# A change to a kernel

A Trainium2 kernel in raw Bass. Each change is traced through the code before it is run; then its result is given, and at the end why.

## The inputs

The reference program's inputs, by name, type and shape:

~~~text
dense_ctx: float32 [512, 16]
ids: int32 [512, 64]
tbl_0: float32 [1000, 16]
tbl_1: float32 [1250, 16]
tbl_2: float32 [125000, 16]
tbl_3: float32 [1000, 16]
tbl_4: float32 [12500, 16]
tbl_5: float32 [125000, 16]
tbl_6: float32 [1250, 16]
tbl_7: float32 [125000, 16]
tbl_8: float32 [125000, 16]
tbl_9: float32 [125000, 16]
tbl_10: float32 [12500, 16]
tbl_11: float32 [1000, 16]
tbl_12: float32 [125000, 16]
tbl_13: float32 [125000, 16]
tbl_14: float32 [125000, 16]
tbl_15: float32 [1000, 16]
tbl_16: float32 [12500, 16]
tbl_17: float32 [125000, 16]
tbl_18: float32 [1250, 16]
tbl_19: float32 [1250, 16]
tbl_20: float32 [1250, 16]
tbl_21: float32 [125000, 16]
tbl_22: float32 [1000, 16]
tbl_23: float32 [125000, 16]
tbl_24: float32 [125000, 16]
tbl_25: float32 [1250, 16]
tbl_26: float32 [125000, 16]
tbl_27: float32 [1250, 16]
tbl_28: float32 [1250, 16]
tbl_29: float32 [12500, 16]
tbl_30: float32 [12500, 16]
tbl_31: float32 [12500, 16]
tbl_32: float32 [12500, 16]
tbl_33: float32 [125000, 16]
tbl_34: float32 [12500, 16]
tbl_35: float32 [12500, 16]
tbl_36: float32 [1000, 16]
tbl_37: float32 [1250, 16]
tbl_38: float32 [1000, 16]
tbl_39: float32 [12500, 16]
tbl_40: float32 [1000, 16]
tbl_41: float32 [1250, 16]
tbl_42: float32 [1250, 16]
tbl_43: float32 [1000, 16]
tbl_44: float32 [1250, 16]
tbl_45: float32 [1250, 16]
tbl_46: float32 [12500, 16]
tbl_47: float32 [12500, 16]
tbl_48: float32 [1250, 16]
tbl_49: float32 [1000, 16]
tbl_50: float32 [1000, 16]
tbl_51: float32 [12500, 16]
tbl_52: float32 [12500, 16]
tbl_53: float32 [1000, 16]
tbl_54: float32 [1000, 16]
tbl_55: float32 [1000, 16]
tbl_56: float32 [1000, 16]
tbl_57: float32 [1250, 16]
tbl_58: float32 [1000, 16]
tbl_59: float32 [1000, 16]
tbl_60: float32 [1250, 16]
tbl_61: float32 [1250, 16]
tbl_62: float32 [1250, 16]
tbl_63: float32 [1250, 16]
W_top1: float32 [400, 512]
b_top1: float32 [512]
W_top2: float32 [512, 256]
b_top2: float32 [256]
W_top3: float32 [256, 1]
L0_rec_W0: float32 [128, 4096]
L0_rec_b0: float32 [128]
L0_rec_W1: float32 [128, 8192]
L0_rec_b1: float32 [128]
L0_rec_W2: float32 [128, 8192]
L0_rec_b2: float32 [128]
~~~

## The kernel

This version passes the check below. Parts that the changes do not touch are left out, as marked.

~~~python
from contextlib import ExitStack
import numpy as np
import concourse.bass as bass
from concourse import mybir
F32 = mybir.dt.float32
F32R = mybir.dt.float32r
I32 = mybir.dt.int32
ALU = mybir.AluOpType
ACT = mybir.ActivationFunctionType
AX = mybir.AxisListType
P = 128
BATCH, FIELDS, EMBED, HID, DENSE = 512, 64, 16, 128, 16
COLS = 512
CHUNK_B = COLS // EMBED
CHUNKS = BATCH // CHUNK_B
HALF_B = CHUNK_B // 2
SHIFTS = 8
PAIR_SHIFTS = 4
QUAD = 4
# ... lines 20 to 22 left out
TILE_B = HALF_ROWS // EMBED
HALVES, BANK_BLOCKS = 2, BLOCKS // 2
GRAM_BANKS = 2
X0_ROWS = 3 * FIELDS
X1_ROWS = HID + SHIFTS
L2_GROUPS = SHIFTS * SHIFTS // QUAD // QUAD
GROUPS = 1 + L2_GROUPS
ALL_GROUPS = CHUNKS * GROUPS
SPLIT_UNITS = 3
L1_SPLIT = 2 * QUAD
L2_SPLIT = L2_GROUPS * SPLIT_UNITS * QUAD
SPLIT_TILES = L1_SPLIT + L2_SPLIT
L1_PLAIN, L2_PLAIN = 2 * QUAD, L2_GROUPS * QUAD
# ... lines 36 to 41 stand in the diff
W2_PART = 16
F_BLOCK = 8
HALF_BLOCKS = FIELDS // F_BLOCK
GRAM_BLOCKS = 2 * HALF_BLOCKS
PLAIN_BLOCKS = W2_PART // F_BLOCK
# ... lines 47 to 52 stand in the diff
def is_plain(k):
    return k % HALF_BLOCKS < PLAIN_BLOCKS
def splits_before(k):
    return sum(not is_plain(n) for n in range(k))
class Chunk:
    def __init__(self, n, r):
        self.n, self.r = n, r
        self.par = r % 2
    def plus(self, k):
        return Chunk(self.n, self.r + k)
    def is_(self, number):
        return isinstance(self.n, int) and 2 * self.n + self.r == number
    def count(self, per_chunk, more=0):
        if isinstance(self.n, int):
            return per_chunk * (2 * self.n + self.r) + more
        return self.n * (2 * per_chunk) + (per_chunk * self.r + more)
    def turn(self, per_turn, more=0):
        if isinstance(self.n, int):
            return per_turn * (self.n + self.r // 2) + more
        return self.n * per_turn + (per_turn * (self.r // 2) + more)
class Group:
    def __init__(self, chunk, j, k=None):
        self.chunk, self.j, self.k = chunk, j, k
        self.is_first = chunk.is_(0) and j == -1
        self.has_layer1 = not chunk.is_(CHUNKS - 1)
        self.is_layer1 = self.layer1_at(0)
    def count(self, per_group, more=0):
        return self.chunk.count(GROUPS * per_group, per_group * (1 + self.j) + more)
    def layer1_at(self, back):
        j = self.j - back
        return j in (-1, 0) if self.chunk.is_(0) else self.has_layer1 and j == 2
    def before(self):
        if self.chunk.is_(0):
            return 1 + self.j, min(1 + self.j, 2)
        return 1 + self.j, 1 + (self.has_layer1 and self.j > 2)
    def units(self, more=0):
        groups, layer1 = self.before()
        return self.chunk.count(2 * GROUPS - 1, 2 * groups - layer1 + more)
    def unit_slot(self, pos):
        groups, layer1 = self.before()
        return (2 * groups - layer1 + pos // 3) % UNIT_SLOTS
    def float_slot(self, pos):
        groups, layer1 = self.before()
        return (groups + layer1 + pos // 3) % FLOAT_SLOTS
    def unit_freed(self, pos):
        past = [(0, 1)] if pos == 3 else []
        for back in range(1, 4):
            past += [(back, 1)] if self.layer1_at(back) else [(back, 3), (back, 1)]
        back, at = past[UNIT_SLOTS - 1]
        return self.freed(back, at)
    def float_freed(self, pos):
        past = [(0, 0)] if pos == 3 else []
        for back in range(1, 4):
            past += [(back, 3), (back, 0)] if self.layer1_at(back) else [(back, 0)]
        back, at = past[FLOAT_SLOTS - 1]
        return self.freed(back, at)
    def freed(self, back, at):
        if self.chunk.is_(0) and self.j - back < -1:
            return None
        return self.count(QUAD, at + 1 - QUAD * back)
    def copies(self, more=0):
        return self.chunk.count(COPIES, PAIR_SHIFTS + self.k + more)
# ... lines 115 to 121 stand in the diff
    if c.is_(1):
        return Group(c.plus(-1), 0, 0)
    return Group(c.plus(-1), 2, 4)
def layer2_group(c, i):
    if c.is_(0):
        return Group(c, i + 1, PAIR_SHIFTS + 2 * i)
# ... lines 128 to 134 stand in the diff
    with ExitStack() as ctx:
        def sb(name, shape, dt=F32):
            return ctx.enter_context(nc.sbuf_tensor(name, shape, dt))
        def ps(name, shape):
            return ctx.enter_context(nc.psum_tensor(name, shape, F32))
        def sem(name):
            return ctx.enter_context(nc.semaphore(name))
# ... lines 142 to 145 left out
        rows = sb("rows", [P, CHUNKS * HALF_B], I32)
        rows_chunk = sb("rows_chunk", [P, 2, HALF_B], I32)
# ... lines 148 to 152 left out
        w_hi = sb("w_hi", [P, SPLIT_TILES, HID], F32R)
        w_lo, w_whole = sb_twice("w_lo", "w_whole", [P, SPLIT_TILES, HID])
# ... lines 155 to 159 left out
        emb = sb("emb", [P, 2, HALF_B * EMBED])
        x0_shift = sb("x0_shift", [P, 2, SHIFTS, COLS])
        land = sb("land", [P, LAND_SLOTS, COLS])
# ... lines 163 to 165 left out
        z_sq = sb("z_sq", [FIELDS, COLS])
        x1 = sb("x1", [P, COLS])
        x2 = sb("x2", [P, COLS])
        x2t = sb("x2t", [P, COLS])
# ... lines 170 to 172 left out
        work = gram[:, :, :].rearrange("p f b -> p (f b)")
# ... lines 174 to 179 left out
        wt1_sb, wt1d_sb = x0_shift[:, 0, 0:3, :], x0_shift[0:DENSE, 0, 3, :]
        dense_sb = emb[0:DENSE, :, :].rearrange("p a n -> p (a n)")
        w2_first = x0_shift[:, 0, 4:8, :].rearrange("p k (t o) -> p (k t) o", o=HID)
        w2_parts = [w2_first] + [w_whole[:, k * W2_PART:(k + 1) * W2_PART, :] for k in range(3)]
        def gram_view(b):
            return b.rearrange("p q (h n) -> p (q h) n", h=CHUNKS // QUAD).rearrange("p c (f b) -> p c f b", f=F_BLOCK)
        gram_buffers = [gram_view(b) for b in (z_float[:, 0], z_float[:, 1], z[:, HALVES_SLOT], x0_shift[:, 1, 0:QUAD], x0_shift[:, 1, QUAD:])]
        GRAM_BUFFERS = len(gram_buffers)
        gram_hi, gram_lo = ([gram_view(b[:, slot]) for slot in range(UNIT_SLOTS)] for b in (z_hi, z_lo))
        GRAM_SLOTS = len(gram_hi)
        wt2_sb = land[:, 0:2, :].rearrange("p a (h n) -> p (a h) n", h=2)
        h1, h2, y_sb = z_float[:, 0], z_float[:, 1], z_sq[0:1, :]
        acc1 = ps("acc1", [P, COLS])
        acc2 = ps("acc2", [P, COLS])
        operand = [ps("operand_even", [P, COLS]), ps("operand_odd", [P, COLS])]
        z_ps = ps("z_ps", [P, 2, COLS])
        turn_gram_ps = ps("turn_gram_ps", [P, COLS])
# ... lines 197 to 205 stand in the diff
        w2_rounded, w2_split = sem("w2_rounded"), sem("w2_split")
        gram_rounded, gram_split = sem("gram_rounded"), sem("gram_split")
        w_rounded, w_split = sem("w_rounded"), sem("w_split")
        w0_staged = sem("w0_staged")
        rows_step, rows_ready, rows_free, rows_copied, gather_begun = (
            sem(s) for s in ("rows_step", "rows_ready", "rows_free", "rows_copied", "gather_begun"))
        w0_summed = sem("w0_summed")
        gathered = [sem("gathered_even"), sem("gathered_odd")]
        x0_stored = [sem("x0_stored_even"), sem("x0_stored_odd")]
        x0_loaded = [sem("x0_loaded_even"), sem("x0_loaded_odd")]
        x0_rest_loaded = [sem("x0_rest_loaded_even"), sem("x0_rest_loaded_odd")]
        x1_stored, gram_stored = sem("x1_stored"), sem("gram_stored")
        landed = [sem(f"landed_{s}") for s in range(LAND_SLOTS)]
        copied, squared = sem("copied"), sem("squared")
        formed = sem("formed")
        halves_formed = sem("halves_formed")
        rounded = sem("rounded")
        halves_rounded = sem("halves_rounded")
        subtracted = sem("subtracted")
        halves_split = sem("halves_split")
        used = sem("used")
        half_used = sem("half_used")
        x2_turned, x0_turned, gram_done = (sem(s) for s in ("x2_turned", "x0_turned", "gram_done"))
        x1_ready, x2_ready, x2t_ready, gram_staged = (sem(s) for s in ("x1_ready", "x2_ready", "x2t_ready", "gram_staged"))
        sum1_ready, sum2_ready, sum3_ready, block_ready = (sem(s) for s in ("sum1_ready", "sum2_ready", "sum3_ready", "block_ready"))
        bias3_ready = sem("bias3_ready")
        gram_loaded = [sem(f"gram_loaded_{s}") for s in range(GRAM_BUFFERS)]
        gram_used, sp_passed = sem("gram_used"), sem("sp_passed")
        top1_done, top2_done, top3_done = sem("top1_done"), sem("top2_done"), sem("top3_done")
        h1_ready, h2_ready, y_ready, y_stored = sem("h1_ready"), sem("h2_ready"), sem("y_ready"), sem("y_stored")
        block = ctx.enter_context(nc.Block())
        @block.sync
        def _(sp):
            def at(*offsets):
                return [x if isinstance(x, int) else sp.compute_val(x) for x in offsets]
            def wait_all(*waits):
                for s, value in [(s, at(value)[0]) for s, value in waits]:
                    sp.wait_ge(s, value)
                sp.sem_inc(sp_passed, 1)
# ... lines 245 to 253 stand in the diff
            sp.dma_start(w1_sb[:, :, :], w1).then_inc(w1_in, 16)
            def store_x0(c):
                offsets = at(*(c.count(X0_ROWS * COLS, s * (COLS // 2)) for s in range(2)))
                wait_all((gathered[c.par], c.turn(16 * HALF_B, 16 * HALF_B)))
                for s in range(2):
                    src = emb[s * FIELDS:(s + 1) * FIELDS, c.par, :].rearrange("p (r n) -> p r n", r=1)
                    dst = bass.AP(x0_scratch.tensor, offsets[s],
                                  [[COLS, FIELDS], [FIELDS * COLS, 3], [1, COLS // 2]])
                    sp.dma_start(dst, src.to_broadcast([FIELDS, 3, COLS // 2])).then_inc(x0_stored[c.par], 16)
            def load_copies(c, first, end, loaded, *waits):
                offset, = at(c.count(X0_ROWS * COLS, first * SHIFTS * COLS))
                wait_all(*waits)
                sp.dma_start(x0_shift[:, c.par, first:end], bass.AP(
# ... lines 267 to 278 stand in the diff
                else:
                    load_copies(c, 0, 1, x0_rest_loaded,
                                (x0_turned, c.count(1, -1)))
            def load_pair(c, m):
# ... lines 283 to 291 stand in the diff
                for half in range(2):
                    sp.dma_start(land[half * FIELDS:(half + 1) * FIELDS, slot, :], bass.AP(
                        x0_scratch.tensor, offsets[half], [[COLS, FIELDS], [1, COLS]])).then_inc(landed[slot], 16)
            def store_x1(c):
                offsets = at(c.count(X1_ROWS * COLS), c.count(X1_ROWS * COLS, HID * COLS))
                wait_all((x1_ready, c.count(1, 1)))
                for offset, n in zip(offsets, (HID, SHIFTS)):
                    sp.dma_start(bass.AP(x1_scratch.tensor, offset, [[COLS, n], [1, COLS]]),
                                 x1[0:n, :]).then_inc(x1_stored, 16)
# ... lines 301 to 307 stand in the diff
                sp.dma_start(land[:, g.land_slot(n), :], bass.AP(
                    x1_scratch.tensor, offset, [[COLS, P], [1, COLS]])).then_inc(landed[g.land_slot(n)], LANDED)
            def store_gram(c, half):
                offset, = at(c.count(2 * F_BLOCK * HALF_B, half * F_BLOCK * HALF_B))
                wait_all((gram_staged, c.count(BLOCKS, 2 * half + 2)))
                sp.dma_start(bass.AP(gram_scratch.tensor, offset,
                                     [[2 * CHUNKS * FIELDS * HALF_B, HID], [2 * CHUNKS * F_BLOCK * HALF_B, HALF_BLOCKS],
                                      [1, F_BLOCK * HALF_B]]),
                             gram[:, :, :].rearrange("p (k f) b -> p k (f b)", f=F_BLOCK)).then_inc(gram_stored, 16)
            def round_(c, near_end=False):
                prev, nxt = c.plus(-1), c.plus(1)
                load_x0(nxt)
                load_x0_rest(nxt)
                load_pair(nxt, 0)
                load_pair(nxt, 1)
                load_x0_base(nxt)
                if not c.is_(1):
                    store_gram(c.plus(-2), 1)
                load_pair(nxt, 2)
                load_pair(nxt, 3)
                for i in range(4, SHIFTS):
                    load_shift(c, i)
                store_gram(prev, 0)
                store_x1(nxt)
                for i in range(LAND_SLOTS):
                    load_shift(nxt, i)
                load_shift(nxt, 3)
                if not near_end:
# ... lines 336 to 356 stand in the diff
            for t, s in ((bt1_sb[:, :], bt1), (bt2_sb[:, :], bt2), (wt3_sb[:, :], wt3)):
                sp.dma_start(t, s).then_inc(top_in, 16)
            for i in range(5, SHIFTS):
                load_shift(c0, i)
            for i in range(4):
                load_shift(c1, i)
            store_x0(c0.plus(2))
            round_(c1)
# ... lines 365 to 368 left out
            round_(end.plus(-1), near_end=True)
            for par in range(2):
                sp.wait_ge(x0_stored[par], 16 * CHUNKS)
            sp.dma_start(dense_sb, dense).then_inc(top_in, 16)
            sp.wait_ge(halves_formed, Group(end.plus(-1), 4).count(2, 2))
            sp.wait_ge(x0_turned, CHUNKS - 1)
            sp.dma_start(wt1_sb, wt1).then_inc(top_in, 16)
            sp.dma_start(wt1d_sb, wt1d).then_inc(top_in, 16)
            sp.dma_start(w2_parts[0], w2[:, 0:W2_PART, :]).then_inc(w2_in[0], 16)
# ... lines 378 to 390 left out
            def load_w2(part, groups_used, units_used=0):
                sp.wait_ge(used, Group(end, groups_used).count(4, units_used))
                sp.dma_start(w2_parts[part], w2[:, part * W2_PART:(part + 1) * W2_PART, :]).then_inc(w2_in[part], 16)
# ... lines 394 to 401 left out
            sp.wait_ge(copied, CHUNKS * COPIES)
            sp.dma_start(wt2_sb, wt2).then_inc(wt2_in, 16)
            sp.wait_ge(gram_stored, 2 * 16 * (CHUNKS - 2))
            sp.wait_ge(used, QUAD * ALL_GROUPS)
# ... lines 406 to 425 left out
        def _(pool):
# ... lines 427 to 429 left out
            def gather(c, js):
                for j in js:
# ... lines 432 to 434 left out
                    ).then_inc(gathered[c.par], 16)
            def low_part(g, pos):
                slot = g.unit_slot(pos)
# ... lines 438 to 463 left out
        def _(dve):
            dve.wait_ge(ids_in, 32)
            for part, cols in enumerate((slice(0, 2 * HALF_B), slice(2 * HALF_B, CHUNKS * HALF_B))):
# ... lines 467 to 473 left out
                dve.tensor_scalar(rows[:, cols], ids_tmp[:, cols], info_sb[:, 2:3], None, ALU.add).then_inc(rows_ready, 1)
            w0_flat = w0_sb[:, :, :].rearrange("p t o -> p (t o)")
            for k in range(L1_PIECES):
                dve.wait_ge(w0_staged, k + 1)
                dve.tensor_tensor(stage[k], piece(w_whole, k), stage[k], ALU.add).then_inc(w0_summed, 1)
            for k, cols in enumerate(PLAIN_PIECES):
# ... lines 480 to 491 stand in the diff
                is_float = pos == 0 or pos == 3 and g.is_layer1
                freed = g.float_freed(pos) if is_float else g.unit_freed(pos)
                if freed is not None:
                    dve.wait_ge(used, freed)
                out = z_float[:, g.float_slot(pos)] if is_float else z[:, g.unit_slot(pos)]
                dve.tensor_tensor(out, *times(bank, QUAD, x0_tiles), ALU.mult).then_inc(formed, 1)
            def form_half(g, half, bank, x0_tiles):
                if not g.is_first or half:
                    dve.wait_ge(halves_split, g.count(2, half))
                dve.tensor_tensor(z_ps[:, :, :], *times(bank, 2, x0_tiles), ALU.mult).then_inc(halves_formed, 1)
            def split_half(g, half):
                dve.wait_ge(halves_rounded, g.count(2, half + 1))
                tiles = slice(2 * half, 2 * half + 2)
                dve.tensor_tensor(z_lo[:, HALVES_SLOT, tiles], z_ps[:, :, :],
                                  z_hi[:, HALVES_SLOT, tiles].bitcast(F32), ALU.subtract).then_inc(halves_split, 1)
            def layer1(c, pos, half=None):
# ... lines 508 to 515 stand in the diff
                    form_half(g, half, pair % 2, x0_shift[:, c.par, 1 + 2 * half:3 + 2 * half])
            def layer2(c, i, pos, half=None):
                g = layer2_group(c, i)
                if pos in (1, 2) and half != 1:
                    dve.wait_ge(copied, g.copies(pos // 2 + 1))
                if i == 0 and pos == 1:
                    dve.wait_ge(x0_rest_loaded[c.par], c.turn(32, 32))
                tile = QUAD * (pos % 2)
                if half is None:
                    form(g, pos, pos // 2, x0_shift[:, c.par, tile:tile + QUAD])
                else:
                    form_half(g, half, pos // 2, x0_shift[:, c.par, tile + 2 * half:tile + 2 * half + 2])
            def form_blocks(c):
                dve.wait_ge(x0_turned, c.count(1, 1))
                if not c.is_(0):
                    dve.wait_ge(gram_done, c.count(HALVES))
                shape = [P, BLOCKS, TILE_B, FIELDS]
                dve.tensor_tensor(
                    blocks[:, :, :, :],
                    x0t_ps[:, 0:BLOCKS, :].rearrange("p (k o) f -> p k o f", o=1).to_broadcast(shape),
# ... lines 536 to 555 left out
            def round_(c):
# ... lines 557 to 570 left out
                split_half(layer1_group(nxt), 1)
# ... lines 572 to 574 left out
                split_half(layer2_group(c, 2), 1)
                layer2(c, 3, 0)
                layer2_middle(c, 3)
                layer2(nxt, 0, 1)
                split_half(layer2_group(c, 3), 1)
# ... lines 580 to 585 stand in the diff
            dve.tensor_tensor(z_lo[:, g0.unit_slot(1)], z[:, g0.unit_slot(1)], z_hi[:, g0.unit_slot(1)].bitcast(F32),
# ... lines 587 to 592 stand in the diff
            split_half(layer1_group(c1), 1)
            sum1(c0)
            layer2(c0, 0, 1)
            layer2(c0, 0, 0)
            for i in range(L2_GROUPS):
                layer2_middle(c0, i)
                after = (c0, i + 1) if i < L2_GROUPS - 1 else (c1, 0)
                layer2(*after, 1)
                split_half(layer2_group(c0, i), 1)
                layer2(*after, 0)
            round_(c1)
# ... lines 604 to 607 left out
            round_(end.plus(-1))
            prev = end.plus(-1)
# ... lines 610 to 643 left out
        def _(act):
            def to_bank(g, n, bank, released=None):
                slot = g.land_slot(n)
                act.wait_ge(landed[slot], g.landed(n))
                if released is not None:
                    act.wait_ge(*released)
                act.activation(operand[bank][:, :], land[:, slot, :], ACT.Copy).then_inc(copied, 1)
            def released_by_layer2(g, bank):
                return (formed, g.count(3, 2)) if bank == 0 else (halves_formed, g.count(2, 2))
            def released_by_layer1(g, bank):
                return (halves_formed, g.count(2, 2)) if bank == 0 else (formed, g.count(3, 3))
            def take_rows(c):
                if c.is_(0) or c.is_(2):
                    act.wait_ge(rows_ready, 1 if c.is_(0) else 2)
                if not (c.is_(0) or c.is_(1)):
                    act.wait_ge(x0_stored[c.par], c.turn(32))
                    act.sem_inc(rows_free, 1)
                act.activation(rows_chunk[:, c.par, :], rows[:, bass.ds(c.count(HALF_B), HALF_B)], ACT.Copy).then_inc(rows_copied, 1)
            def round_unit(g, pos):
                act.wait_ge(formed, g.count(3, pos))
                act.activation(z_hi[:, g.unit_slot(pos)], z[:, g.unit_slot(pos)], ACT.Copy).then_inc(rounded, 1)
            def round_half(g, half):
                act.wait_ge(halves_formed, g.count(2, half + 1))
                if not g.is_first:
                    if half == 0:
                        act.wait_ge(half_used, g.count(1))
                    else:
                        act.wait_ge(used, g.count(4, -1))
                act.activation(z_hi[:, HALVES_SLOT, 2 * half:2 * half + 2], z_ps[:, :, :], ACT.Copy).then_inc(halves_rounded, 1)
# ... lines 673 to 679 stand in the diff
                    act.wait_ge(x1_stored, c.count(32))
                    act.wait_ge(sum1_ready, c.count(1))
                act.activation(x1[:, :], acc1[:, :], ACT.Identity, bias=bias_sb[:, 0:1]).then_inc(x1_ready, 1)
            def take_x2(c):
                act.wait_ge(used, layer2_group(c, 3).count(4, 4))
                if not c.is_(0):
                    act.wait_ge(sum2_ready, c.count(1))
                    act.wait_ge(x2_turned, c.count(1))
                act.activation(x2[:, :], acc2[:, :], ACT.Identity, bias=bias_sb[:, 1:2]).then_inc(x2_ready, 1)
            def take_x2t(c):
                act.wait_ge(x2_turned, c.count(1, 1))
                if not c.is_(0):
                    act.wait_ge(gram_done, c.count(HALVES))
                act.activation(x2t[:, :], turn_gram_ps[:, :], ACT.Copy).then_inc(x2t_ready, 1)
            def take_gram(c, half, bank):
                act.wait_ge(gram_done, c.count(HALVES, half + 1))
                if bank == 0 and not (c.is_(0) and half == 0):
                    act.wait_ge(gram_stored, c.count(32, 16 * half))
                act.activation(gram[:, :, :].rearrange("p f (k r b) -> p r k b f", k=BANK_BLOCKS, r=GRAM_BANKS)[:, bank],
                               gram_banks[bank].rearrange("p (k b f) -> p k b f", k=BANK_BLOCKS, f=FIELDS),
                               ACT.Copy).then_inc(gram_staged, 1)
            def round_(c, look_up=True):
# ... lines 702 to 738 left out
                to_bank(f, 0, 0, released_by_layer2(e, 0))
# ... lines 740 to 742 left out
                to_bank(f, 1, 1, released_by_layer2(e, 1))
                round_unit(f, 1)
                take_gram(prev, 1, 1)
            c0, c1 = Chunk(0, 0), Chunk(0, 1)
            g0, g1 = layer1_group(c0), layer1_group(c1)
            take_rows(c0)
            take_rows(c1)
            act.wait_ge(w0_in, 64)
            for k in range(L1_PIECES):
                act.activation(stage[k], w0b_split_flat[:, k * COLS:(k + 1) * COLS], ACT.Copy).then_inc(w0_staged, 1)
            for k, cols in enumerate(PLAIN_PIECES):
                act.activation(stage[L1_PIECES + k][:, 0:cols.stop - cols.start], w0b_stage[:, cols], ACT.Copy).then_inc(w0_staged, 1)
            for k in range(L1_PIECES):
# ... lines 756 to 788 stand in the diff
            round_unit(first, 1)
            for i in range(L2_GROUPS):
                g = layer2_group(c0, i)
                after = layer2_group(c0, i + 1) if i < L2_GROUPS - 1 else layer2_group(c1, 0)
                to_bank(after, 0, 0, released_by_layer2(g, 0))
                round_half(g, 0)
                round_unit(g, 3)
                if i == 0:
                    take_x1(c1)
                round_half(g, 1)
                to_bank(after, 1, 1, released_by_layer2(g, 1))
                round_unit(after, 1)
            round_(c1)
# ... lines 802 to 805 left out
            prev = end.plus(-1)
# ... lines 807 to 830 left out
            def round_w2(part):
                tiles = slice((part - 1) * W2_PART, part * W2_PART)
                act.wait_ge(w2_in[part], 16)
                act.activation(w_hi[:, tiles, :], w_whole[:, tiles, :], ACT.Copy).then_inc(w2_rounded, 1)
            def round_gram(k):
# ... lines 836 to 841 left out
                act.activation(gram_hi[n % GRAM_SLOTS], gram_buffers[k % GRAM_BUFFERS], ACT.Copy).then_inc(gram_rounded, 1)
# ... lines 843 to 856 left out
            act.activation(sums[:, 2, :], z_ps[:, 1, :], ACT.Identity, bias=bias3_sb[:, 0:1]).then_inc(sum3_ready, 1)
            act.wait_ge(top_in, 6 * 16)
            for m, bank in enumerate((acc1[:, :], operand[0][:, :], operand[1][:, :], z_ps[:, 0, :])):
                act.wait_ge(top1_done, m + 1)
                act.activation(h1[:, m, :], bank, ACT.Relu, bias=bt1_sb[:, m:m + 1]).then_inc(h1_ready, 1)
            for m, bank in enumerate((turn_gram_ps[:, :], x0t_ps[:, :, :].rearrange("p b f -> p (b f)"))):
                act.wait_ge(top2_done, m + 1)
                act.activation(h2[:, m, :], bank, ACT.Relu, bias=bt2_sb[:, m:m + 1]).then_inc(h2_ready, 1)
            act.wait_ge(top3_done, 1)
            act.activation(y_sb, acc2[0:1, :], ACT.Copy).then_inc(y_ready, 1)
        @block.tensor
        def _(pe):
            def float_unit(g, acc, weights, tile0, pos=0, start=False, stop=False):
                pe.wait_ge(formed, g.count(3, 2 if pos == 0 else 3))
                for q in range(QUAD):
                    mm = pe.matmul(acc[:, :], weights[:, tile0 + q, :], z_float[:, g.float_slot(pos), q, :],
                                   start=start and q == 0, stop=stop and q == QUAD - 1)
                mm.then_inc(used, 1)
            def split_tile(acc, tile, slot, q, stop):
                for n, (w, zz) in enumerate(((w_hi, z_hi), (w_hi, z_lo), (w_lo, z_hi))):
                    mm = pe.matmul(acc[:, :], w[:, tile, :], zz[:, slot, q, :], start=False, stop=stop and n == 2)
                return mm
            def split_unit(g, pos, acc, tile0, stop=False):
                pe.wait_ge(subtracted, g.units((pos + 1) // 2))
                for q in range(QUAD):
                    mm = split_tile(acc, tile0 + q, g.unit_slot(pos), q, stop and q == QUAD - 1)
                mm.then_inc(used, 1)
            def halves_unit(g, acc, tile0):
                for half, done in enumerate((half_used, used)):
                    pe.wait_ge(halves_split, g.count(2, half + 1))
                    for q in (2 * half, 2 * half + 1):
                        mm = split_tile(acc, tile0 + q, HALVES_SLOT, q, False)
                    mm.then_inc(done, 1)
            def layer1(c):
                g = layer1_group(c)
                pe.wait_ge(squared, c.count(1, 1))
# ... lines 893 to 925 left out
            def gram_of(c, half):
# ... lines 927 to 931 left out
                for k in range(BANK_BLOCKS):
                    b = half * BANK_BLOCKS + k
                    for r in range(GRAM_BANKS):
                        rows = slice(r * HALF_ROWS, (r + 1) * HALF_ROWS)
                        mm = pe.matmul(gram_banks[r][:, k * TILE_B * FIELDS:(k + 1) * TILE_B * FIELDS],
                                       x2t[rows, b * P:(b + 1) * P],
                                       blocks[rows, b].rearrange("p b f -> p (b f)"), start=True, stop=True)
                mm.then_inc(gram_done, 1)
            def round_(c, last=False):
                prev = c.plus(-1)
# ... lines 942 to 947 left out
                if not last:
                    layer1(c.plus(1))
                layer2(c, 2, (0,))
                gram_of(prev, 1)
                layer2(c, 2, (1, 2, 3))
# ... lines 953 to 964 stand in the diff
            turn_x0(c0)
            round_(c0.plus(1))
            with pe.Fori(0, (CHUNKS - 4) // 2) as n:
                round_(Chunk(n, 2))
                round_(Chunk(n, 3))
            end = Chunk(0, CHUNKS - 1)
            round_(end.plus(-1))
            round_(end, last=True)
            top_banks = (acc1[:, :], operand[0][:, :], operand[1][:, :], z_ps[:, 0, :])
# ... lines 974 to 980 left out
            def layer3(k):
                half, fb = k // HALF_BLOCKS, k % HALF_BLOCKS
                acc = z_ps[:, 1, half * half_b:(half + 1) * half_b]
                first, last = fb == 0, fb == HALF_BLOCKS - 1
                if is_plain(k):
                    pe.wait_ge(gram_loaded[k % GRAM_BUFFERS], 16 * (k // GRAM_BUFFERS + 1))
                    pe.wait_ge(w2_in[0], 16)
                    for f in range(F_BLOCK):
                        mm = pe.matmul(acc, w2_parts[0][:, fb * F_BLOCK + f, :], gram_buffers[k % GRAM_BUFFERS][:, :, f, :],
                                       start=first and f == 0, stop=False)
                else:
                    n = splits_before(k)
                    slot = n % GRAM_SLOTS
                    pe.wait_ge(gram_split, n + 1)
                    pe.wait_ge(w2_split, fb * F_BLOCK // W2_PART)
                    for f in range(F_BLOCK):
                        tile = (fb - PLAIN_BLOCKS) * F_BLOCK + f
                        for m, (w, g) in enumerate(((w_hi, gram_hi), (w_hi, gram_lo), (w_lo, gram_hi))):
                            mm = pe.matmul(acc, w[:, tile, :], g[slot][:, :, f, :], start=False,
                                           stop=last and f == F_BLOCK - 1 and m == 2)
                mm.then_inc(gram_used, 1)
# ... lines 1002 to 1020 left out
            for m, bank in enumerate((turn_gram_ps[:, :], x0t_ps[:, :, :].rearrange("p b f -> p (b f)"))):
                for k in range(TOP1 // P):
                    if m == 0:
                        pe.wait_ge(h1_ready, k + 1)
                    mm = pe.matmul(bank, wt2_sb[:, k, m * P:(m + 1) * P], h1[:, k, :],
                                   start=k == 0, stop=k == TOP1 // P - 1)
                mm.then_inc(top2_done, 1)
            for k in range(TOP2 // P):
                pe.wait_ge(h2_ready, k + 1)
                mm = pe.matmul(acc2[0:1, :], wt3_sb[:, k:k + 1], h2[:, k, :], start=k == 0, stop=k == TOP2 // P - 1)
            mm.then_inc(top3_done, 1)
# ... lines 1032 to 1037 stand in the diff
    g = (p + SHIFTS * k) % FIELDS
    return f.reshape(P, 16), g.reshape(P, 16)
def kernel(**inputs):
    import concourse.bacc as bacc
    from concourse.bass_utils import run_bass_kernel_spmd as run
    a = {k: np.asarray(v) for k, v in inputs.items()}
    table_list = [a[f"tbl_{f}"] for f in range(FIELDS)]
    sizes = np.array([t.shape[0] for t in table_list])
    first_row = np.concatenate([[0], np.cumsum(sizes)[:-1]])
    info = np.tile(np.stack([sizes, sizes - 1, first_row], axis=1), (2, 1)).astype(np.float32)
    ids = a["ids"].reshape(CHUNKS, 2, HALF_B, FIELDS).transpose(1, 3, 0, 2).reshape(P, CHUNKS * HALF_B)
    w0 = a["L0_rec_W0"]
    f, g = pair_fields()
    once = (f - g) % FIELDS == FIELDS // 2
    pairs = w0[:, f * FIELDS + g].transpose(1, 2, 0).reshape(P, 1, QUAD, QUAD * HID)
    pairs_turned = w0[:, g * FIELDS + f].transpose(1, 2, 0)
    pairs_turned[once] = 0
    pairs_turned = pairs_turned.reshape(P, 1, QUAD, QUAD * HID)
    squares = np.zeros((P, HID), np.float32)
# ... lines 1057 to 1063 stand in the diff
        "w0a_split": pairs[:, :, [0, 2]].reshape(P, L1_SPLIT, HID), "w0b_split": pairs_turned[:, :, [0, 2]].reshape(P, L1_SPLIT, HID),
        "w1": w1[:, :, 0].reshape(P, L2_PLAIN, HID), "w1_split": w1[:, :, 1:].reshape(P, L2_SPLIT, HID), "w2": w2,
        "bias": np.stack([a["L0_rec_b0"], a["L0_rec_b1"], a["L0_rec_b2"]], axis=1),
        "wt1": a["W_top1"][0:3 * HID].reshape(3, P, TOP1).transpose(1, 0, 2), "wt1d": a["W_top1"][3 * HID:],
        "bt1": a["b_top1"].reshape(TOP1 // P, P).T, "wt2": a["W_top2"].reshape(TOP1 // P, P, TOP2).transpose(1, 0, 2),
        "bt2": a["b_top2"].reshape(TOP2 // P, P).T, "wt3": a["W_top3"].reshape(TOP2 // P, P).T,
        "ident": np.eye(P, dtype=np.float32),
        "mask": (np.arange(P)[:, None] % HALF_ROWS // EMBED == np.arange(TILE_B)[None, :]).astype(np.float32),
    }
    arrays = {k: np.ascontiguousarray(v) for k, v in arrays.items()}
# ... lines 1074 to 1077 left out
    build(nc, out=out, **aps)
    got = run(nc, [{f"in_{k}": v for k, v in arrays.items()}], core_ids=[0])
    return got.results[0]["out_y"]
~~~

## The check

Each version is built for the chip and then run in the instruction-level simulator with its race detector on. The run must end, and the outputs must be finite and agree with the reference within bounds. A version can fail by a data race, a semaphore race, a deadlock, NaN or inf, wrong values, a read of memory that it has not written, or a refusal by the build. The simulator fills memory that was never written with NaN and refuses most reads of bytes that still belong to an earlier tile.

## Change 1, to the kernel above

~~~diff
--- before.py
+++ after.py
@@ -36,6 +36,10 @@
 FLOAT_SLOTS, UNIT_SLOTS = 2, 3
 HALVES_SLOT = UNIT_SLOTS
 L1_PAIR = {1: 0, 0: 1, 2: 2, 3: 3}
+FIRST_CHUNKS = 2
+FIRST_PAIRS = FIRST_CHUNKS * PAIR_SHIFTS
+PLACED = QUAD // 2
+TURN_COLS = P + SHIFTS * QUAD
 COPIES = PAIR_SHIFTS + SHIFTS
 LAND_SLOTS = 3
 LANDED = 2 * 16
@@ -47,6 +51,7 @@
 TOP1, TOP2 = 512, 256
 PIECE = COLS // HID
 L1_PIECES, SPLIT_PIECES = L1_SPLIT // PIECE, SPLIT_TILES // PIECE
+LATE_PIECES, STAGES = 3, 3
 PLAIN_PIECES = (slice(0, COLS), slice(COLS, 2 * COLS), slice(2 * COLS, (L1_PLAIN + 1) * HID))
 def piece(weights, k):
     return weights[:, k * PIECE:(k + 1) * PIECE, :].rearrange("p t o -> p (t o)")
@@ -115,7 +120,10 @@
     def land_slot(self, n):
         return (PAIR_SHIFTS + self.k + n) % LAND_SLOTS
     def landed(self, n):
-        return self.chunk.count(LANDED * COPIES // LAND_SLOTS, LANDED * ((PAIR_SHIFTS + self.k + n) // LAND_SLOTS + 1))
+        slot = self.land_slot(n)
+        not_loaded = sum(k % LAND_SLOTS == slot for k in range(FIRST_PAIRS))
+        return self.chunk.count(LANDED * COPIES // LAND_SLOTS,
+                                LANDED * ((PAIR_SHIFTS + self.k + n) // LAND_SLOTS + 1 - not_loaded))
 def layer1_group(c):
     if c.is_(0):
         return Group(c, -1, -PAIR_SHIFTS)
@@ -128,7 +136,7 @@
     if i < 2 or c.is_(CHUNKS - 1):
         return Group(c, i, 2 * i)
     return Group(c, i + 1, PAIR_SHIFTS + 2 * i)
-def build(nc, ids, field_info, tables, dense, w0a, w0b, w0a_split, w0b_split, w1, w1_split, w2, bias, wt1, wt1d, bt1, wt2, bt2, wt3, ident, mask, out):
+def build(nc, ids, field_info, tables, dense, w0a, w0b, w0a_split, w0b_split, w1, w1_split, w2, bias, wt1, wt1d, bt1, wt2, bt2, wt3, ident, mask, turns, pair_turns, out):
     x0_scratch = nc.dram_tensor("x0_scratch", (CHUNKS, X0_ROWS, COLS), F32, kind="Internal").ap()
     x1_scratch = nc.dram_tensor("x1_scratch", (CHUNKS, X1_ROWS, COLS), F32, kind="Internal").ap()
     gram_scratch = nc.dram_tensor("gram_scratch", (HID, HALF_BLOCKS, 2 * CHUNKS, F_BLOCK * HALF_B), F32, kind="Internal").ap()
@@ -197,9 +205,18 @@
         x0t_ps = ps("x0t_ps", [P, 2 * BLOCKS, FIELDS])
         gram_banks = [turn_gram_ps[:, :], x0t_ps[:, :, :].rearrange("p b f -> p (b f)")]
         def stage_of(k):
-            return stage[k if k < L1_PIECES else (k - L1_PIECES) % len(stage)]
+            if k < L1_PIECES:
+                return stage[k]
+            if k < SPLIT_PIECES - LATE_PIECES:
+                return stage[(k - L1_PIECES) % STAGES]
+            return stage[len(stage) - SPLIT_PIECES + k]
         stage = [z_ps[:, 0, :], z_ps[:, 1, :], acc2[:, :], turn_gram_ps[:, :],
                  x0t_ps[:, :, :].rearrange("p b f -> p (b f)")]
+        turns_sb = x2t[:, 0:2 * TURN_COLS].rearrange("p (s n) -> p s n", s=2)
+        pair_turns_sb = work.rearrange("p (s m n) -> p s m n", s=2, m=PAIR_SHIFTS)
+        turn_banks = (turn_gram_ps[:, :], x0t_ps[:, :, :].rearrange("p b f -> p (b f)"))
+        turns_in, shift_turned = sem("turns_in"), sem("shift_turned")
+        placed_even, placed_odd = sem("placed_even"), sem("placed_odd")
         ids_in, const_in, w0_in, w1_in, w1_split_in, top_in = (sem(s) for s in ("ids_in", "const_in", "w0_in", "w1_in", "w1_split_in", "top_in"))
         wt2_in = sem("wt2_in")
         w2_in = [sem(f"w2_in_{k}") for k in range(FIELDS // W2_PART)]
@@ -245,9 +262,12 @@
             sp.dma_start(ids_sb, ids).then_inc(ids_in, 16)
             sp.dma_start(info_sb[:, :], field_info).then_inc(ids_in, 16)
             sp.dma_start(w_whole[:, 0:L1_SPLIT, :], w0a_split).then_inc(w0_in, 16)
+            sp.dma_start(turns_sb, turns).then_inc(turns_in, 16)
             sp.dma_start(w0b_split_stage, w0b_split).then_inc(w0_in, 16)
             sp.dma_start(w0_sb[:, :, :], w0a).then_inc(w0_in, 16)
             sp.dma_start(w0b_stage, w0b).then_inc(w0_in, 16)
+            sp.wait_ge(rows_ready, 2)
+            sp.dma_start(pair_turns_sb, pair_turns).then_inc(turns_in, 16)
             sp.dma_start(w_whole[:, L1_SPLIT:, :], w1_split).then_inc(w1_split_in, 16)
             for t, s in ((bias_sb, bias), (ident_sb, ident), (mask_sb, mask)):
                 sp.dma_start(t[:, :], s).then_inc(const_in, 16)
@@ -267,12 +287,13 @@
                     x0_scratch.tensor, offset,
                     [[COLS, P], [SHIFTS * COLS, end - first], [1, COLS]])).then_inc(loaded[c.par], 16)
             def load_x0(c):
-                waits = [(x0_stored[c.par], c.turn(32, 32))]
-                if not (c.is_(0) or c.is_(1)):
-                    waits.append((halves_formed, Group(c.plus(-2), 4).count(2, 2)))
-                load_copies(c, 1, 5, x0_loaded, *waits)
+                load_copies(c, 1, 5, x0_loaded, (x0_stored[c.par], c.turn(32, 32)),
+                            (halves_formed, Group(c.plus(-2), 4).count(2, 2)))
             def load_x0_rest(c):
-                load_copies(c, 5, SHIFTS, x0_rest_loaded)
+                if c.is_(0) or c.is_(1):
+                    load_copies(c, 5, SHIFTS, x0_rest_loaded, (x0_stored[c.par], c.turn(32, 32)))
+                else:
+                    load_copies(c, 5, SHIFTS, x0_rest_loaded)
             def load_x0_base(c):
                 if c.is_(0) or c.is_(1):
                     load_copies(c, 0, 1, x0_rest_loaded)
@@ -283,9 +304,7 @@
                 g = layer1_group(c)
                 offsets = at(*(c.count(X0_ROWS * COLS, (half * (FIELDS + PAIR_SHIFTS) + m) * COLS) for half in range(2)))
                 slot = g.land_slot(m)
-                waits = []
-                if not (c.is_(0) and m < LAND_SLOTS):
-                    waits.append((copied, g.copies(m - LAND_SLOTS + 1)))
+                waits = [(copied, g.copies(m - LAND_SLOTS + 1))]
                 if m == LAND_SLOTS:
                     waits.append((squared, c.count(1, 1)))
                 wait_all(*waits)
@@ -301,7 +320,9 @@
             def load_shift(c, i):
                 g, n = layer2_group(c, i // 2), i % 2
                 offset, = at(c.count(X1_ROWS * COLS, i * COLS))
-                waits = [(copied, g.copies(n - LAND_SLOTS + 1))]
+                waits = []
+                if not (c.is_(0) and i < LAND_SLOTS):
+                    waits.append((copied, g.copies(n - LAND_SLOTS + 1)))
                 if i == 0:
                     waits.append((x1_stored, c.count(32, 32)))
                 wait_all(*waits)
@@ -336,21 +357,12 @@
                     store_x0(c.plus(2))
             c0, c1 = Chunk(0, 0), Chunk(0, 1)
             store_x0(c0)
-            sp.wait_ge(x0_stored[0], 32)
-            load_pair(c0, 0)
-            load_x0(c0)
-            load_pair(c0, 1)
-            load_pair(c0, 2)
             load_x0_rest(c0)
             load_x0_base(c0)
-            load_pair(c0, 3)
             store_x0(c1)
-            load_x0(c1)
-            for m in range(PAIR_SHIFTS):
-                load_pair(c1, m)
             load_x0_rest(c1)
+            load_x0_base(c1)
             store_x1(c0)
-            load_x0_base(c1)
             for i in range(5):
                 load_shift(c0, i)
             store_x1(c1)
@@ -480,12 +492,19 @@
                 bank = stage[L1_PIECES + k][:, 0:cols.stop - cols.start]
                 dve.wait_ge(w0_staged, L1_PIECES + k + 1)
                 dve.tensor_tensor(w0_flat[:, cols], w0_flat[:, cols], bank, ALU.add).then_inc(w0_summed, 1)
-            for k in range(SPLIT_PIECES):
+            def split_weights(k):
                 dve.wait_ge(w_rounded, k + 1)
                 dve.tensor_tensor(piece(w_lo, k), stage_of(k), piece(w_hi, k).bitcast(F32),
                                   ALU.subtract).then_inc(w_split, 1)
+            for k in range(SPLIT_PIECES - LATE_PIECES):
+                split_weights(k)
             dve.wait_ge(const_in, 48)
             dve.tensor_scalar(bias3_sb[:, :], bias_sb[:, 2:3], float(EMBED), None, ALU.mult).then_inc(bias3_ready, 1)
+            def place_even(c):
+                for n in range(PLACED):
+                    shift = 2 * n + 2
+                    dve.wait_ge(shift_turned, c.count(QUAD, shift))
+                    dve.tensor_copy(x0_shift[:, c.par, shift, :], turn_banks[1]).then_inc(placed_even, 1)
             def times(bank, tiles, x0_tiles):
                 return operand[bank][:, :].rearrange("p (q n) -> p q n", q=1).to_broadcast([P, tiles, COLS]), x0_tiles
             def form(g, pos, bank, x0_tiles):
@@ -508,8 +527,11 @@
                 g, pair = layer1_group(c), L1_PAIR[pos]
                 if half != 1:
                     dve.wait_ge(copied, g.copies(pair + 1))
-                if pair == 0:
-                    dve.wait_ge(x0_loaded[c.par], c.turn(16, 16))
+                if pair == 0 and (c.is_(0) or c.is_(1)):
+                    dve.wait_ge(placed_odd, c.count(PLACED, PLACED))
+                    dve.wait_ge(placed_even, c.count(PLACED, PLACED))
+                elif pair == 0:
+                    dve.wait_ge(x0_loaded[c.par], c.turn(16))
                 if half is None:
                     form(g, pos, pair % 2, x0_shift[:, c.par, 1:5])
                 else:
@@ -580,6 +602,7 @@
                 layer2(nxt, 0, 0)
             c0, c1 = Chunk(0, 0), Chunk(0, 1)
             g0 = layer1_group(c0)
+            place_even(c0)
             layer1(c0, 1)
             layer1(c0, 0)
             dve.wait_ge(rounded, 1)
@@ -587,6 +610,9 @@
                               ALU.subtract).then_inc(subtracted, 1)
             layer1_middle(c0)
             split_half(g0, 1)
+            for k in range(SPLIT_PIECES - LATE_PIECES, SPLIT_PIECES):
+                split_weights(k)
+            place_even(c1)
             layer1(c1, 1)
             layer1(c1, 0)
             layer1_middle(c1)
@@ -673,7 +699,11 @@
             def square(c):
                 if not c.is_(0):
                     act.wait_ge(used, layer1_group(c.plus(-1)).count(4, 1))
-                act.activation(z_sq[:, :], land[0:FIELDS, layer1_group(c).land_slot(0), :], ACT.Square).then_inc(squared, 1)
+                first = c.is_(0) or c.is_(1)
+                if first:
+                    act.wait_ge(copied, layer1_group(c).copies(1))
+                src = operand[0][0:FIELDS, :] if first else land[0:FIELDS, layer1_group(c).land_slot(0), :]
+                act.activation(z_sq[:, :], src, ACT.Square).then_inc(squared, 1)
             def take_x1(c):
                 act.wait_ge(used, layer1_group(c).count(4, 4))
                 if not c.is_(0):
@@ -756,33 +786,37 @@
                 act.wait_ge(w0_summed, k + 1)
                 act.activation(piece(w_hi, k), stage[k], ACT.Copy).then_inc(w_rounded, 1)
             act.wait_ge(w1_split_in, 16)
-            for k in range(L1_PIECES, SPLIT_PIECES):
+            for k in range(L1_PIECES, SPLIT_PIECES - LATE_PIECES):
                 before = k - L1_PIECES
-                if L1_PIECES <= before < len(stage):
+                if L1_PIECES <= before < STAGES:
                     act.wait_ge(w0_summed, before + 1)
                 else:
-                    act.wait_ge(w_split, before + 1 if before < L1_PIECES else k - len(stage) + 1)
+                    act.wait_ge(w_split, before + 1 if before < L1_PIECES else k - STAGES + 1)
                 act.activation(stage_of(k), piece(w_whole, k), ACT.Copy)
                 act.activation(piece(w_hi, k), piece(w_whole, k), ACT.Copy).then_inc(w_rounded, 1)
-            to_bank(g0, 0, 0)
-            to_bank(g0, 1, 1)
+            def place_odd(c):
+                for n in range(PLACED):
+                    shift = 2 * n + 1
+                    act.wait_ge(shift_turned, c.count(QUAD, shift))
+                    act.activation(x0_shift[:, c.par, shift, :], turn_banks[0], ACT.Copy).then_inc(placed_odd, 1)
+            place_odd(c0)
             square(c0)
-            to_bank(g0, 2, 0, (formed, 1))
             round_unit(g0, 1)
-            to_bank(g0, 3, 1, (formed, 2))
+            act.wait_ge(w_split, SPLIT_PIECES - LATE_PIECES)
+            act.wait_ge(placed_even, PLACED)
+            for k in range(SPLIT_PIECES - LATE_PIECES, SPLIT_PIECES):
+                act.activation(stage_of(k), piece(w_whole, k), ACT.Copy)
+                act.activation(piece(w_hi, k), piece(w_whole, k), ACT.Copy).then_inc(w_rounded, 1)
             round_half(g0, 0)
             round_half(g0, 1)
-            take_rows(c0.plus(2))
-            to_bank(g1, 0, 0, released_by_layer1(g0, 0))
-            to_bank(g1, 1, 1, released_by_layer1(g0, 1))
+            place_odd(c1)
             square(c1)
             act.wait_ge(const_in, 48)
-            to_bank(g1, 2, 0, (formed, g1.count(3, 1)))
             round_unit(g1, 1)
             take_x1(c0)
-            to_bank(g1, 3, 1, (formed, g1.count(3, 2)))
             round_half(g1, 0)
             round_half(g1, 1)
+            take_rows(c0.plus(2))
             first = layer2_group(c0, 0)
             to_bank(first, 0, 0, released_by_layer1(g1, 0))
             to_bank(first, 1, 1, released_by_layer1(g1, 1))
@@ -953,12 +987,48 @@
                 layer2(c, 3, range(QUAD))
                 turn_x0(c)
             c0 = Chunk(0, 0)
+            def turn(c, bank, weights):
+                for s in range(2):
+                    mm = pe.matmul(bank[:, s * (COLS // 2):(s + 1) * (COLS // 2)], weights(s), emb[:, c.par, :],
+                                   start=True, stop=True)
+                return mm
+            def turn_pair(c, m):
+                turn(c, operand[m % 2][:, :], lambda s: pair_turns_sb[:, s, m, :]).then_inc(copied, 1)
+            def turn_shift(c, k):
+                odd = k % 2
+                placed = placed_odd if odd else placed_even
+                if not (c.is_(0) and k <= 2):
+                    pe.wait_ge(placed, c.count(PLACED, (k - 1) // 2))
+                turn(c, turn_banks[1 - odd], lambda s: turns_sb[:, s, SHIFTS * k:SHIFTS * k + P]).then_inc(shift_turned, 1)
+            def turn_first(c):
+                g = layer1_group(c)
+                pe.wait_ge(gathered[c.par], 16 * HALF_B)
+                if not c.is_(0):
+                    pe.wait_ge(halves_formed, g.count(2))
+                turn_pair(c, 0)
+                for k in range(1, QUAD + 1):
+                    turn_shift(c, k)
+                if not c.is_(0):
+                    pe.wait_ge(formed, g.count(3))
+                turn_pair(c, 1)
+            def turn_rest(c):
+                g = layer1_group(c)
+                pe.wait_ge(formed, g.count(3, 1))
+                pe.wait_ge(squared, c.count(1, 1))
+                turn_pair(c, 2)
+                pe.wait_ge(formed, g.count(3, 2))
+                turn_pair(c, 3)
+            pe.wait_ge(turns_in, 32)
             pe.wait_ge(w0_summed, L1_PIECES + len(PLAIN_PIECES))
+            turn_first(c0)
+            turn_rest(c0)
             pe.wait_ge(w_split, L1_PIECES)
             layer1(c0)
+            pe.wait_ge(w_split, SPLIT_PIECES)
+            turn_first(c0.plus(1))
+            turn_rest(c0.plus(1))
             layer1(c0.plus(1))
             pe.wait_ge(w1_in, 16)
-            pe.wait_ge(w_split, SPLIT_PIECES)
             pe.wait_ge(const_in, 48)
             for i in range(L2_GROUPS):
                 layer2(c0, i, range(QUAD))
@@ -1032,6 +1102,12 @@
 def shift_rows():
     p, i, k = np.meshgrid(np.arange(P), np.arange(SHIFTS), np.arange(SHIFTS), indexing="ij")
     return ((p + i) % HID) * FIELDS + (p + SHIFTS * k) % FIELDS
+def turn_matrices():
+    r, s = np.arange(P)[:, None, None], np.arange(2)[None, :, None]
+    shifts = (r // FIELDS == s) & (r % FIELDS == np.arange(TURN_COLS) % FIELDS)
+    m, p = np.arange(PAIR_SHIFTS)[:, None], np.arange(P)[None, :]
+    pairs = (r[..., None] // FIELDS == s[..., None]) & (r[..., None] % FIELDS == (p + m + PAIR_SHIFTS * (p >= FIELDS)) % FIELDS)
+    return shifts.astype(np.float32), pairs.astype(np.float32)
 def pair_fields():
     p, m, k = np.meshgrid(np.arange(P), np.arange(PAIR_SHIFTS), np.arange(1, 5), indexing="ij")
     f = (p + m + PAIR_SHIFTS * (p >= FIELDS)) % FIELDS
@@ -1057,7 +1133,9 @@
     squares[0:FIELDS] = w0[:, np.arange(FIELDS) * (FIELDS + 1)].T
     w1 = a["L0_rec_W1"][:, shift_rows().reshape(P, -1)].transpose(1, 2, 0).reshape(P, L2_GROUPS, QUAD, QUAD * HID)
     w2 = a["L0_rec_W2"].reshape(HID, HID, FIELDS).transpose(1, 2, 0)
+    turns, pair_turns = turn_matrices()
     arrays = {
+        "turns": turns, "pair_turns": pair_turns,
         "ids": ids, "field_info": info, "tables": np.concatenate(table_list, axis=0), "dense": a["dense_ctx"].T,
         "w0a": np.concatenate([pairs[:, :, [1, 3]].reshape(P, -1), squares], axis=1).reshape(P, L1_PLAIN + 1, HID),
         "w0b": np.concatenate([pairs_turned[:, :, [1, 3]].reshape(P, -1), np.zeros_like(squares)], axis=1),
~~~

### Trace

1. Hunks in order.
- Constants: `FIRST_PAIRS` = 8, `PLACED` = 2, `TURN_COLS` = 160, `LATE_PIECES, STAGES` = 3, 3.
- `landed(n)` subtracts `not_loaded` per land slot.
- `build` gains `turns`, `pair_turns`.
- `stage_of`: late pieces go to `stage[2..4]`. `turns_sb` aliases `x2t`, `pair_turns_sb` aliases `work` (`gram`). New semaphores `turns_in`, `shift_turned`, `placed_even`, `placed_odd`.
- SP: two new loads; `sp.wait_ge(rows_ready, 2)`; waits of `load_x0`, `load_x0_rest`, `load_pair`, `load_shift` change; pair and x0 loads of chunks 0 and 1 go.
- DVE: `split_weights`, `place_even`, new `layer1` waits.
- ACT: `square` reads `operand[0]` for chunks 0 and 1; `place_odd`; late staging; eight `to_bank` calls go; `take_rows(c0.plus(2))` moves.
- PE: `turn_pair` writes the `operand` banks and increments `copied`; `turn_shift` writes `turn_banks`.
- Host: `turn_matrices`.

2. Counts. `SPLIT_TILES` = 8 + 48 = 56, `PIECE` = 4, `L1_PIECES` = 2, `SPLIT_PIECES` = 14. Pieces 0, 1 use stage 0, 1; pieces 2..10 use stage (k−2)%3; pieces 11, 12, 13 use `stage[5-14+k]` = acc2, turn_gram_ps, x0t_ps. ACT waits: k=2, 3 take `w_split` 1, 2; k=4 takes `w0_summed` 3; k=5..10 take `w_split` k−2, the piece three back in the same stage. These fit.

3. Shapes. `turns_sb` is 320 of 512 columns, and shift 4 reads 32:160, inside 160. `pair_turns_sb` needs 2·4·128 = 1024 elements; `store_gram` gives `gram` 8 × 128 = 1024. Each `turn` matmul is fp32 with N = 256 into half a bank. Two `start=True` matmuls in one bank clear bits only and nothing accumulates, so both halves keep their data.

4. `landed`. k%3 over 0..7 gives `not_loaded` 3, 3, 2. Chunk 0, shift 0: `g.k` = 4, index 8, slot 2, 8//3+1−2 = 1, value 32. Shift 1: index 9, slot 0, 4−3 = 1. Shift 2: index 10, slot 1, 1. Chunk 1, shift 0: index 4, slot 1, 128 + 32·(2−3) = 96; slot 1 has seen indices 10, 13 and now 16, three loads, 96. Correct. `x0_loaded`: chunk 2 waits `c.turn(16)` = 16, its first load.

5. Do the early turns collide with staging? `turn_banks` are stage 3 and 4, last read by DVE sums 4 and 5; `pe.wait_ge(w0_summed, 5)` covers them. Early pieces use stage 0..2 only. Shift 3 waits `placed_odd` 1, shift 4 `placed_even` 1. Chunk 1 shifts 1, 2 wait for 2 and 2, and `pe.wait_ge(w_split, SPLIT_PIECES)` stands before them, so the late pieces are read out. ACT's late writes come after `round_unit(g0, 1)`, whose `formed` 1 is raised by a form that waited `placed_odd` 2, and after `act.wait_ge(placed_even, PLACED)`; acc2 is freed by `w_split` 11. z_ps: DVE finishes pieces up to 10 before `form_half`.

6. Deadlock? ACT runs late staging, then `round_half(g0, 0)`; DVE needs `halves_rounded`, then `w_rounded` 12..14, all issued earlier on ACT. PE `turn_rest(c0)` needs `formed` 1, 2 and `squared` 1, none of which needs `used` for the first group. For chunk 1, `form(g1, 1)` and `form(g1, 0)` wait at most on `used` from `layer1(c0)`, already issued by PE. `formed` ≥ `g.count(3)` = 3 comes from chunk 0. `take_rows` of chunk 2 waits `x0_stored[0]` 32, long met. No cycle shows.

7. Two incrementers of `copied`. PE gives 1..8, ACT gives 9 onward. ACT's first `to_bank(first, 0, 0, …)` waits `halves_formed` = g1.count(2, 2), and the half forms themselves wait `copied` ≥ 7 at most. The half forms use pair 2; the eighth increment is `turn_pair(c1, 3)`, gated by `formed` g1.count(3, 2). Can ACT's increment be the eighth? `to_bank` also waits `landed`, hence `x1_stored`, hence `take_x1(c0)`, which waits `used` of `layer1(c0)` only. PE issues `turn_rest(c1)` after that, so this chain does not cover pair 3.

8. The order inside `layer1_middle` then matters. Its body is left out. The printed evidence: `round_unit(g, pos)` waits `formed` g.count(3, 3) for pos 3, and `split_half(g, 1)` follows `layer1_middle`. ACT before `to_bank(first, 0)` passes `round_half(g1, 1)`, with `halves_formed` at g1.count(2, 2) and `act.wait_ge(used, g.count(4, -1))`. With g1.j = 0, g.count(4, −1) = 4 − 1 = 3, a unit of group g0. No wait on `formed` g1.count(3, 3) stands before bank 0's copy; that wait belongs to bank 1.

9. So the order depends on whether DVE forms pos 3 before half 1. `form_half(g, 1)` waits `halves_split` g.count(2, 1), which needs ACT's `round_half(g, 0)`. In the passing code `to_bank(g1, 3, 1, …)` stood before `round_half(g1, 0)` on ACT, and one engine gave all increments, so either DVE order was sound there. If pos 3 is formed before half 1, DVE's wait `copied` ≥ 8 precedes `halves_formed` = 4 and ACT's ninth increment follows PE's eighth. If pos 3 comes after half 1, DVE's wait `copied` ≥ 8 could be met by ACT's increment. PE's `turn_pair(c1, 3)` stands behind `squared` 2 and a formed count, both reached before half 0, so in time it is far earlier. The two-step half chain (form 0, ACT round, split 0, form 1) leaves a gap that pos 3 fills naturally, and `layer2(c, i)` waits `copied` for `pos in (1, 2)` only, which allows either. The printed lines neither close nor prove this.

10. Removed blocks. `sp.wait_ge(x0_stored[0], 32)` is replaced by the wait in `load_x0_rest`; `load_x0_base` follows on SP. `to_bank(g, 2, 0, formed 1)` becomes PE's `formed` and `squared` waits, covering both readers of `operand[0]`. DVE form and ACT square both read `operand[0]` after `copied` 1: `form(g0, 1)` waits `copied` 1 and the placed counts, `square(c0)` waits `copied` 1 after `place_odd`. Nothing orders these two reads of one PSUM bank. The Trainium skill, PSUM — Partial Sum Buffer, states that a ScalarE read and a VectorE read on one bank × quadrant collide, reads against reads included. Partitions 0:64 overlap. Both start right after the last placements, so they overlap in time. Before the change `square` read `land` in SBUF.

11. Aliases. `x2t` and `gram` are overwritten by `take_x2t` and `take_gram`, after `x2_turned` and `gram_done`, PE increments later than all turns. `emb` is regathered for chunk 2 after `take_rows`, now behind `round_half(g1, 1)`, so PE's reads of parity 0 are complete; chunk 3's placement in `round_` is later still. Earlier users of `work` are left out; the `rows_ready` 2 wait and `ids_tmp` suggest the id scratch, which it covers. `w0b` staging views are left out as well. `x0_shift` slots 1:5 are ordered by `placed_*`.

12. Weighing. Counts, shapes and waits close. Step 9 is open and rests on unseen lines. Step 10 is printed and holds on every schedule: `square` on ACT and `form(g0, 1)` on DVE touch `operand_even` with no semaphore between them, for chunks 0 and 1. It comes first in time as well. Whether the race detector flags read against read in PSUM, the Trainium skill does not say, which leaves real room for a pass. The forecast is a PSUM bank conflict at that pair.

Verdict before the run: it fails with a data race (chance of passing: 42 in 100).

### Result

The version failed with a data race.

~~~text
PsumBankConflict: PSUM bank conflict (core 0): DVE READ(operand_even) and the earlier Activation READ(operand_even) both use PSUM bank 2, partitions 0-31, and nothing orders them: the earlier instruction is Activation instruction #30 and engine DVE is only synchronized with Activation instructions through #29.
Prior Instruction I-2110 : ACT Activation wait:S[copied]>=1 out=[dt.float32@z_sq_set:[[512, 64], [1, 512]]] in=[dt.float32@operand_even_set:[[512, 64], [1, 512]], 0, 1, 0] func=ActivationFunctionType.Square  update:S[squared]++1
Current Instruction I-1267 : DVE TensorTensor wait:S[placed_even]>=2 out=[dt.float32@z_set:[[8192, 128], [1, 2048]]] in=[dt.float32@operand_even_set:[[512, 128], [0, 4], [1, 512]], dt.float32@x0_shift_set+512:[[8192, 128], [1, 2048]]] op=AluOpType.mult  update:S[formed]++1
~~~

## Trying a fix

Step 10 found it: Activation #30, `square(c0)` (I-2110), and DVE I-1267, `form(g0, 1)`, read `operand_even`, bank 2, unordered. A repair can order both reads for chunks 0 and 1; a DVE wait on `squared` in their shared `layer1` branch supplies it.

~~~diff
--- before.py
+++ after.py
@@ -531,4 +531,5 @@
                     dve.wait_ge(placed_odd, c.count(PLACED, PLACED))
                     dve.wait_ge(placed_even, c.count(PLACED, PLACED))
+                    dve.wait_ge(squared, c.count(1, 1))
                 elif pair == 0:
                     dve.wait_ge(x0_loaded[c.par], c.turn(16))
~~~

The counts are 1 and 2, so each first form follows its own chunk's square. `square(c0)` needs only `copied` and the odd placements; `square(c1)` also needs `used` 1 from `layer1(c0)`. None needs the form that now waits, so no cycle arises. What remains is `copied` with two incrementing engines, whose order at count 8 rests on the left-out `layer1_middle`, and the unseen staging views. Those are smaller risks than the cured pair. Chance of passing: 77 in 100.

The patched version passed the check.

The run confirms that the added wait removes the conflict with no deadlock; the patched version was not run on a chip. It cures the fault, giving up only the overlap of the two reads. `square(c0)` does not need "only" the placements: earlier ACT waits on `w0_summed` and `w_split` precede it. Moving `square` after `round_unit(g, 1)`, which waits for that form, would order them too. The try names the staging views as unseen: they stand on left-out lines, and the run reports no fault there.

## Why change 1 failed

The rule is in the Trainium skill, PSUM — Partial Sum Buffer: two engines on one bank × quadrant at the same time collide, ScalarE read against VectorE read included, with an error status and mostly wrong data for the readers. On a chip the fault is met when the two reads overlap in time. Before the change `square` read `land` in SBUF and never touched this bank.

The trace in hindsight. Step 10 decided it, naming the pair, the bank and the rule; its claim that the two reads overlap in time is likely but not shown, and the fault does not need it. The result settles the doubt in step 12: the checker flags read against read in PSUM.

Step 9 rested on the left-out `layer1_middle`. The patched version leaves the `copied` increments of `turn_pair` and `to_bank` as they were and passes, so the simulator reports no race there. Step 11 guessed at the earlier users of `work` and at where `round_` takes chunk 3's rows, both left out.

To carry over. When a change gives an engine a new access, even a read, to a PSUM bank × quadrant that another engine also reads or writes, check that semaphores, directly or through other engines, order the completion of one access before the start of the other. A shared wait on the producer does not order two readers of one bank × quadrant.
